# A change to a kernel

A Trainium2 kernel in raw Bass. Each change is traced through the code before it is run; then its result is given, and at the end why.

## The inputs

From the reference program:

~~~python
kernel_name = 'mk_adaln_attn_ffn_d1_seqx_r2_7b9f08'
~~~

The reference program's inputs, by name, type and shape:

~~~text
x: float32 [64, 128, 512]
cond_1024: float32 [64, 512]
L0_cond_W_z: float32 [512, 512]
L0_cond_U_z: float32 [512, 512]
L0_cond_C_z: float32 [512, 512]
L0_cond_b_z: float32 [512]
L0_cond_W_r: float32 [512, 512]
L0_cond_U_r: float32 [512, 512]
L0_cond_C_r: float32 [512, 512]
L0_cond_b_r: float32 [512]
L0_cond_W: float32 [512, 512]
L0_cond_U: float32 [512, 512]
L0_cond_C: float32 [512, 512]
L0_cond_b: float32 [512]
L0_attn_W: float32 [512, 512]
L0_attn_bias: float32 [512]
L0_cond2_weight: float32 [512, 512]
L0_ffn_W_r: float32 [512, 512]
L0_ffn_W_k: float32 [512, 512]
L0_ffn_W_v: float32 [512, 512]
L0_ffn_mu_r: float32 [512]
L0_ffn_mu_k: float32 [512]
~~~

## The kernel

This version passes the check below.

~~~python
from contextlib import ExitStack
import numpy as np
import concourse.bass as bass
from concourse import mybir
F32 = mybir.dt.float32
F32R = mybir.dt.float32r
F16 = mybir.dt.float16
U32 = mybir.dt.uint32
ALU = mybir.AluOpType
ACT = mybir.ActivationFunctionType
AX_X = mybir.AxisListType.X
RMAX = bass.bass_isa.ReduceOp.max
P = 128
B, T, D = 64, 128, 512
KT = D // P
STEPS = 4
WINDOWS = T // STEPS
N = STEPS * B
HALF = KT // 2
STATE_SCALE = 2.0 ** 14
WEIGHT_TOP = 2.0 ** 14
TINY = 2.0 ** -90
EXPONENT = 0x7F800000
PASSES = ((0, 0), (0, 1), (1, 0))
EPS = 1e-08
YS_SCALE = float(np.float32(1.0) / np.sqrt(np.float32(D)))
W16 = ["attn", "u_r", "u_z", "u_h"]
W32 = ["cond", "key", "gate", "value", "w_r", "w_z", "w_h"]
WC = ["c_z", "c_r", "c_h"]
SLOT_OF = {"c_z": 0, "w_z": 2, "c_h": 1, "w_h": 3, "c_r": 2, "u_r": 4, "w_r": 3, "u_z": 2, "u_h": 4,
           "attn": 3, "cond": 2, "cond_sq": 2, "gate": 4, "value": 4, "key": 2}
SPLIT_ORDER = ["w_z", "w_h", "u_r", "w_r", "u_z", "u_h", "cond", "gate", "attn", "value", "key"]
LOW_BY = {"dve": ["w_z", "u_r", "u_z", "u_h", "attn"],
          "pool": ["w_h", "w_r", "cond", "gate", "value", "key"]}
MAX_ORDER = [n for n in SPLIT_ORDER if n in W16]
B_R, B_Z, B_H, MU_R, MU_K = range(5)
NVEC = 5
PRODUCTS = ["attn", "hproj", "cond", "key", "gate", "value", "rproj", "zproj"]
def gru_ffn_kernel(nc, x, weights, small, bias_row, out):
    ctx = ExitStack()
    with ctx:
        def sb(name, shape, dt=F32):
            return ctx.enter_context(nc.sbuf_tensor(name, shape, dt))
        def sem(name):
            return ctx.enter_context(nc.semaphore(name))
        def psum(name, shape):
            return ctx.enter_context(nc.psum_tensor(name, shape, F32))
        wt = {n: sb("w_" + n, [P, 2, KT, D], F32R) for n in W32}
        wt |= {n: sb("w_" + n, [P, 2, KT, D], F16) for n in W16}
        x_parts = sb("x_parts", [P, 2, KT, N], F32R)
        with nc.sbuf_tensor("stage_ab", [P, 2, KT, D], F32) as stage_ab:
            pass
        a_parts = sb("a_parts", [P, 2, KT, N], F32R)
        b_parts = sb("b_parts", [P, 2, KT, N], F32R)
        hist = sb("hist", [P, 2, KT, STEPS, B], F16)
        rh_parts = sb("rh_parts", [P, 2, KT, B], F16)
        YW = (STEPS + 1) * B
        scratch = sb("scratch", [P, 5 * KT * N + KT * YW])
        bufs = scratch[:, 0:5 * KT * N].rearrange("p (i k n) -> p i k n", i=5, k=KT)
        rproj, zproj, x2, raw, hproj = (bufs[:, i] for i in range(5))
        yy = scratch[:, 5 * KT * N:5 * KT * N + KT * YW].rearrange("p (k n) -> p k n", k=KT)
        y_now = yy[:, :, B:YW]
        y_shift = yy[:, :, 0:N]
        def rows(first):
            return scratch[:, first * KT * N:first * KT * N + KT * D].rearrange("p (k m) -> p k m", k=KT)
        slots = [rows(0), rows(4), stage_ab[:, 0], stage_ab[:, 1], rows(2)]
        x_next = scratch[:, 5 * KT * N:6 * KT * N].rearrange("p (k n) -> p k n", k=KT)
        ysq = scratch[:, 6 * KT * N:6 * KT * N + KT * B].rearrange("p (k b) -> p k b", k=KT)
        dinv, dtmp = (stage_ab[:, 1, i, 0:KT * B].rearrange("p (k b) -> p k b", k=KT) for i in range(2))
        work = sb("work", [P, 4 * KT * B])
        rg, zg, hc, state = (work[:, i * KT * B:(i + 1) * KT * B].rearrange("p (k b) -> p k b", k=KT)
                             for i in range(4))
        kept = rg
        bias_in, bias_sum = work[0:1, 0:D], work[0:1, D:2 * D]
        cond_v = {n: sb("v_" + n, [P, KT, B]) for n in WC}
        ys = sb("ys", [P, KT, B])
        demod = sb("demod", [P, KT, B])
        vec = sb("vec", [P, NVEC, KT])
        rest = sb("rest", [P, NVEC, KT])
        attn_bias = sb("attn_bias", [P, KT])
        wmax = sb("wmax", [P, len(W16)])
        wtop = sb("wtop", [P, len(W16)])
        wpow = sb("wpow", [P, len(W16)])
        wrec = sb("wrec", [P, len(W16)])
        wscale = sb("wscale", [P, len(W16)])
        unscale = sb("unscale", [P, len(W16)])
        zero = sb("zero", [P, 1])
        one = sb("one", [P, 1])
        eps = sb("eps", [P, 1])
        ps_r, ps_z, ps_c = (psum("ps_" + n, [P, 2, KT, B]) for n in "rzc")
        ps_even = [psum(f"ps_even{h}", [P, HALF, N]) for h in range(2)]
        ps_demod = psum("ps_demod", [P, KT, B])
        ps_odd = [psum(f"ps_odd{h}", [P, HALF, N]) for h in range(2)]
        small_in = sem("small_in")
        stage_in = [sem(f"stage_in{i}") for i in range(len(slots))]
        consts_done, bias_done, bias_acc, bias_col = sem("consts_done"), sem("bias_done"), sem("bias_acc"), sem("bias_col")
        cgate_acc, cgate_taken = sem("cgate_acc"), sem("cgate_taken")
        scan_done, sq_done, demod_acc, demod_done = sem("scan_done"), sem("sq_done"), sem("demod_acc"), sem("demod_done")
        ysq_done, root_done = sem("ysq_done"), sem("root_done")
        max_done, top_done, pow_done, scale_done = sem("max_done"), sem("top_done"), sem("pow_done"), sem("scale_done")
        w_hi, w_lo = sem("w_hi"), {e: sem("w_lo_" + e) for e in LOW_BY}
        cleared = sem("cleared")
        r_acc, z_acc, c_acc = sem("r_acc"), sem("z_acc"), sem("c_acc")
        acc = {n: sem(n + "_acc") for n in PRODUCTS}
        taken = {n: sem(n + "_taken") for n in PRODUCTS}
        r_part, z_part, c_part = sem("r_part"), sem("z_part"), sem("c_part")
        r_pre, z_pre, c_pre = sem("r_pre"), sem("z_pre"), sem("c_pre")
        r_sig, z_sig, c_tanh = sem("r_sig"), sem("z_sig"), sem("c_tanh")
        rh_full, rh_hi, rh_ready = sem("rh_full"), sem("rh_hi"), sem("rh_ready")
        zh_done, kept_done, zc_done, state_done = sem("zh_done"), sem("kept_done"), sem("zc_done"), sem("state_done")
        h_hi, h_ready = sem("h_hi"), sem("h_ready")
        x_hi, x_ready = sem("x_hi"), sem("x_ready")
        x2_done, xs_done, xs_hi, xs_ready = sem("x2_done"), sem("xs_done"), sem("xs_hi"), sem("xs_ready")
        prev_k_tile, mix_k, xk_hi, xk_ready = sem("prev_k_tile"), sem("mix_k"), sem("xk_hi"), sem("xk_ready")
        prev_r_tile, mix_r, xr_hi, xr_ready = sem("prev_r_tile"), sem("mix_r"), sem("xr_hi"), sem("xr_ready")
        y_kept = sem("y_kept")
        relu_sq, kact_hi, kact_ready = sem("relu_sq"), sem("kact_hi"), sem("kact_ready")
        out_ready = sem("out_ready")
        raw_in = [sem(f"raw_in{h}") for h in range(2)]
        res_in = [sem(f"res_in{h}") for h in range(2)]
        out_stored = [sem(f"out_stored{h}") for h in range(2)]
        def wait(eng, semaphore, value):
            if not isinstance(value, int) or value > 0:
                eng.wait_ge(semaphore, value)
        def halves(g, h):
            return 2 * g + h + 1
        def steps(g, s):
            return STEPS * g + s + 1
        def products(g, s):
            return STEPS * g + s
        def half(buf, h):
            return buf[:, HALF * h:HALF * h + HALF]
        def over_time(a):
            k = a.shape[1]
            return a.unsqueeze(2).broadcast_to([P, k, STEPS, B])
        def by_time(a):
            return a.rearrange("p k (t b) -> p k t b", t=STEPS)
        def at_step(a, s):
            return a[:, :, s * B:(s + 1) * B]
        def occupants(name):
            names = list(SLOT_OF)
            return [n for n in names[:names.index(name)] if SLOT_OF[n] == SLOT_OF[name]]
        def staged(eng, name):
            loads = [n for n in occupants(name) if n in weights] + [name]
            eng.wait_ge(stage_in[SLOT_OF[name]], 16 * len(loads))
            return slots[SLOT_OF[name]]
        def used_up(eng, name):
            if name in WC:
                eng.wait_ge(cgate_acc, WC.index(name) + 1)
            elif name == "cond_sq":
                eng.wait_ge(demod_acc, 1)
            else:
                low_done(eng, name)
        def low_done(eng, name):
            for e, names in LOW_BY.items():
                if name in names:
                    eng.wait_ge(w_lo[e], names.index(name) + 1)
        def weights_split(eng, name):
            eng.wait_ge(w_hi, SPLIT_ORDER.index(name) + 1)
            low_done(eng, name)
        block = ctx.enter_context(nc.Block())
        @block.sync
        def _(sp):
            def load_raw(g, dst=raw):
                for h in range(2):
                    sp.dma_start(half(dst, h), x[g][:, HALF * h:HALF * h + HALF]).then_inc(raw_in[h], 16)
            def load_res(g):
                for h in range(2):
                    wait(sp, out_stored[h], 16 * g)
                    sp.dma_start(half(x2, h), x[g][:, HALF * h:HALF * h + HALF]).then_inc(res_in[h], 16)
            sp.dma_start(vec[:, :, :], small[:, 0:NVEC * KT]).then_inc(small_in, 16)
            sp.dma_start(ys[:, :, :], small[:, NVEC * KT:NVEC * KT + KT * B]).then_inc(small_in, 16)
            sp.dma_start(bias_in, bias_row).then_inc(small_in, 16)
            load_raw(0)
            for name in weights:
                if name == "u_r":
                    sp.wait_ge(x_ready, halves(0, 1))
                if name == "attn":
                    used_up(sp, "c_h")
                    load_raw(1, x_next)
                if occupants(name):
                    used_up(sp, occupants(name)[-1])
                sp.dma_start(slots[SLOT_OF[name]], weights[name]).then_inc(stage_in[SLOT_OF[name]], 16)
            used_up(sp, "value")
            load_res(0)
            def window(g, gru=True, proj=True):
                if proj:
                    sp.wait_ge(kact_ready, halves(g - 1, 1))
                    load_raw(g + 1)
                for h in range(2):
                    sp.wait_ge(out_ready, halves(g - 1, h))
                    sp.dma_start(out[g - 1][:, HALF * h:HALF * h + HALF], half(x2, h)).then_inc(out_stored[h], 16)
                if gru:
                    load_res(g)
            with sp.Fori(1, WINDOWS - 1) as g:
                window(g)
            window(WINDOWS - 1, proj=False)
            window(WINDOWS, gru=False, proj=False)
            for h in range(2):
                sp.wait_ge(out_stored[h], 16 * WINDOWS)
        @block.tensor
        def _(pe):
            def tile_product(ps_tile, w, data, m, ks, first, last, **group):
                for k in ks:
                    for i, (wp, dp) in enumerate(PASSES):
                        mm = pe.matmul(ps_tile, w[:, wp, k, m * P:(m + 1) * P], data(dp, k),
                                       start=first and k == ks[0] and i == 0,
                                       stop=last and k == ks[-1] and i == len(PASSES) - 1, **group)
                return mm
            def step_product(ps, w, data, done):
                for m in range(KT):
                    rows = slice(m * P, (m + 1) * P)
                    for k in range(KT):
                        pe.matmul(ps[:, :, m], wt[w][:, 0, k, rows], data(slice(0, 2), k), start=k == 0, stop=False)
                        mm = pe.matmul(ps[:, 0, m], wt[w][:, 1, k, rows], data(0, k), start=False, stop=k == KT - 1)
                mm.then_inc(done, 1)
            def reset_product(s):
                step_product(ps_r, "u_r", lambda dp, k: hist[:, dp, k, (s - 1) % STEPS], r_acc)
            def update_product(s):
                step_product(ps_z, "u_z", lambda dp, k: hist[:, dp, k, (s - 1) % STEPS], z_acc)
            def reset_update(g, s):
                pe.wait_ge(h_ready, steps(g, s) - 1)
                reset_product(s)
                update_product(s)
            def candidate(g, s):
                pe.wait_ge(rh_ready, products(g, s))
                step_product(ps_c, "u_h", lambda dp, k: rh_parts[:, dp, k], c_acc)
            def by_rows(name, ps, w, data, m):
                mm = tile_product(ps[m // HALF][:, m % HALF], wt[w], data, m, range(KT), True, True)
                if m % HALF == HALF - 1:
                    mm.then_inc(acc[name], 1)
            def by_cols(name, ps, w, data, k):
                for m in range(KT):
                    mm = tile_product(ps[m // HALF][:, m % HALF], wt[w], data, m, [k],
                                      k == 0 and m % HALF == 0, k == KT - 1, skip_group_check=True)
                    if k == KT - 1 and m % HALF == HALF - 1:
                        mm.then_inc(acc[name], 1)
            def parts(buf):
                return lambda dp, k: buf[:, dp, k]
            def attn(g, ms, gru=True):
                for m in ms:
                    if m % HALF == 0:
                        if gru:
                            pe.wait_ge(taken["rproj"], halves(g, m // HALF))
                        else:
                            pe.wait_ge(taken["gate"], halves(g - 2, m // HALF))
                            wait(pe, h_ready, STEPS * g)
                    by_rows("attn", ps_even, "attn", lambda dp, k: hist[:, dp, k].rearrange("p t b -> p (t b)"), m)
            def hidden_proj(g, ms):
                for m in ms:
                    if m % HALF == 0:
                        wait(pe, taken["zproj"], halves(g, m // HALF))
                    by_rows("hproj", ps_odd, "w_h", parts(x_parts), m)
            def cond(g, ms):
                for m in ms:
                    if m == 0:
                        pe.wait_ge(xs_ready, halves(g - 1, 1))
                    if m % HALF == 0:
                        pe.wait_ge(taken["attn"], halves(g - 1, m // HALF))
                    by_rows("cond", ps_even, "cond", parts(a_parts), m)
            def key(g, ks, gru=True):
                for k in ks:
                    if k == 0:
                        if gru:
                            pe.wait_ge(taken["hproj"], halves(g, 1))
                        else:
                            pe.wait_ge(taken["value"], halves(g - 2, 1))
                    if k % HALF == 0:
                        pe.wait_ge(xk_ready, halves(g - 1, k // HALF))
                    by_cols("key", ps_odd, "key", parts(b_parts), k)
            def gate(g, ks):
                for k in ks:
                    if k == 0:
                        pe.wait_ge(taken["cond"], halves(g - 1, 1))
                    if k % HALF == 0:
                        pe.wait_ge(xr_ready, halves(g - 1, k // HALF))
                    by_cols("gate", ps_even, "gate", parts(x_parts), k)
            def value(g, ks):
                for k in ks:
                    if k == 0:
                        pe.wait_ge(taken["key"], halves(g - 1, 1))
                    if k % HALF == 0:
                        pe.wait_ge(kact_ready, halves(g - 1, k // HALF))
                    by_cols("value", ps_odd, "value", parts(a_parts), k)
            def reset_proj(g, ms, setup=False):
                for m in ms:
                    if m == 0:
                        pe.wait_ge(x_ready, halves(g + 1, 1))
                    if m % HALF == 0 and not setup:
                        pe.wait_ge(taken["gate"], halves(g - 1, m // HALF))
                    if m % HALF == 0 and setup:
                        wait(pe, taken["rproj"], halves(g, m // HALF))
                    by_rows("rproj", ps_even, "w_r", parts(x_parts), m)
            def update_proj(g, ms, setup=False):
                for m in ms:
                    if m % HALF == 0 and not setup:
                        pe.wait_ge(taken["value"], halves(g - 1, m // HALF))
                    if m % HALF == 0 and setup:
                        wait(pe, taken["hproj"], halves(g, m // HALF))
                    by_rows("zproj", ps_odd, "w_z", parts(x_parts), m)
            def window(g, gru=True, proj=True, first=False):
                every = range(KT)
                def ready(name):
                    if first:
                        weights_split(pe, name)
                if gru:
                    reset_update(g, 0)
                ready("attn")
                attn(g, every, gru)
                if gru:
                    hidden_proj(g, every)
                    candidate(g, 0)
                ready("cond")
                cond(g, every)
                if gru:
                    reset_update(g, 1)
                ready("key")
                key(g, range(0, 3), gru)
                if gru:
                    candidate(g, 1)
                key(g, range(3, 4), gru)
                ready("gate")
                gate(g, range(0, 2))
                if gru:
                    reset_update(g, 2)
                gate(g, range(2, 4))
                ready("value")
                value(g, range(0, 1))
                if gru:
                    candidate(g, 2)
                value(g, range(1, 4))
                if gru:
                    reset_update(g, 3)
                if proj:
                    reset_proj(g, every)
                if gru:
                    candidate(g, 3)
                if proj:
                    update_proj(g, every)
            def condition(name, ps):
                w = staged(pe, name)
                for m in range(KT):
                    for k in range(KT):
                        mm = pe.matmul(ps[:, 0, m], w[:, k, m * P:(m + 1) * P], ys[:, k], start=k == 0, stop=k == KT - 1)
                mm.then_inc(cgate_acc, 1)
            pe.wait_ge(consts_done, 4)
            pe.wait_ge(bias_done, 1)
            for m in range(KT):
                mm = pe.matmul(ps_odd[1][:, 0, m:m + 1], bias_sum[:, m * P:(m + 1) * P], one[0:1, :],
                               start=True, stop=True)
            mm.then_inc(bias_acc, 1)
            pe.wait_ge(small_in, 48)
            condition("c_z", ps_z)
            pe.wait_ge(x_ready, halves(0, 1))
            weights_split(pe, "w_z")
            pe.wait_ge(bias_col, 1)
            for m in range(KT):
                by_rows("zproj", ps_odd, "w_z", parts(x_parts), m)
            condition("c_r", ps_r)
            condition("c_h", ps_c)
            weights_split(pe, "w_h")
            hidden_proj(0, range(KT))
            weights_split(pe, "w_r")
            for m in range(KT):
                by_rows("rproj", ps_even, "w_r", parts(x_parts), m)
            pe.wait_ge(cgate_taken, len(WC))
            weights_split(pe, "u_r")
            pe.wait_ge(h_ready, 1)
            reset_product(1)
            weights_split(pe, "u_z")
            update_product(1)
            reset_proj(0, range(KT), setup=True)
            weights_split(pe, "u_h")
            candidate(0, 1)
            update_proj(0, range(0, 2), setup=True)
            reset_update(0, 2)
            update_proj(0, [2], setup=True)
            candidate(0, 2)
            pe.wait_ge(sq_done, 1)
            pe.wait_ge(ysq_done, 2)
            w = slots[SLOT_OF["cond_sq"]]
            for m in range(KT):
                for k in range(KT):
                    mm = pe.matmul(ps_demod[:, m], w[:, k, m * P:(m + 1) * P], ysq[:, k],
                                   start=k == 0, stop=k == KT - 1)
            mm.then_inc(demod_acc, 1)
            reset_update(0, 3)
            candidate(0, 3)
            update_proj(0, [3], setup=True)
            window(1, first=True)
            with pe.Fori(2, WINDOWS - 1) as g:
                window(g)
            window(WINDOWS - 1, proj=False)
            window(WINDOWS, gru=False, proj=False)
        @block.scalar
        def _(act):
            def sigmoid(buf, pre, done, n):
                act.wait_ge(pre, n)
                act.activation(buf, buf, ACT.Sigmoid).then_inc(done, 1)
            def reset_gate(g, s):
                sigmoid(rg, r_pre, r_sig, products(g, s))
            def update_gate(g, s):
                sigmoid(zg, z_pre, z_sig, products(g, s))
            def tanh(g, s):
                act.wait_ge(c_pre, products(g, s))
                act.activation(hc, hc, ACT.Tanh).then_inc(c_tanh, 1)
            def take_attn(q, h):
                if h == 0:
                    wait(act, out_ready, halves(q - 1, 1))
                act.wait_ge(acc["attn"], halves(q, h))
                for m in range(HALF):
                    a = act.activation(y_now[:, HALF * h + m], ps_even[h][:, m], ACT.Identity,
                                       bias=attn_bias[:, HALF * h + m:HALF * h + m + 1],
                                       scale=unscale[:, W16.index("attn"):W16.index("attn") + 1])
                a.then_inc(taken["attn"], 1)
            def split_hi(dst, src, ready, done, q, h):
                act.wait_ge(ready, halves(q, h))
                act.copy(half(dst[:, 0], h), half(src, h)).then_inc(done, 1)
            def prev(q, h, mu, done, last_reader):
                wait(act, last_reader, halves(q, h))
                if last_reader is x_ready:
                    act.wait_ge(taken["cond"], halves(q, h))
                for m in range(HALF * h, HALF * h + HALF):
                    act.mul(raw[:, m], y_shift[:, m], rest[:, mu, m:m + 1]).then_inc(done, 1)
            def keep_last(q):
                act.wait_ge(prev_r_tile, KT * (q + 1))
                act.copy(yy[:, :, 0:B], yy[:, :, N:YW]).then_inc(y_kept, 1)
            def relu(q, h):
                act.wait_ge(acc["key"], halves(q, h))
                act.wait_ge(xr_ready, halves(q, h))
                act.activation(half(raw, h), ps_odd[h][:, :, :], ACT.Relu).then_inc(taken["key"], 1)
            def take_gate(q, h):
                act.wait_ge(y_kept, q + 1)
                act.wait_ge(acc["gate"], halves(q, h))
                act.activation(half(y_now, h), ps_even[h][:, :, :], ACT.Sigmoid).then_inc(taken["gate"], 1)
            def split_x(g, h, setup=False, src=raw):
                act.wait_ge(raw_in[h], 16 * (g + 1))
                if not setup:
                    act.wait_ge(acc["gate"], halves(g - 2, 1))
                elif g > 0:
                    act.wait_ge(acc["rproj"], halves(g - 1, 1))
                act.copy(half(x_parts[:, 0], h), half(src, h)).then_inc(x_hi, 1)
            def window(g, gru=True, proj=True, first=False):
                q = g - 1
                if gru:
                    reset_gate(g, 0)
                    update_gate(g, 0)
                take_attn(q, 0)
                take_attn(q, 1)
                if first:
                    used_up(act, "key")
                split_hi(a_parts, y_now, xs_done, xs_hi, q, 0)
                split_hi(a_parts, y_now, xs_done, xs_hi, q, 1)
                if gru:
                    tanh(g, 0)
                prev(q, 0, MU_K, prev_k_tile, x_ready)
                if first:
                    act.wait_ge(demod_done, 5)
                split_hi(b_parts, raw, mix_k, xk_hi, q, 0)
                prev(q, 1, MU_K, prev_k_tile, x_ready)
                if gru:
                    reset_gate(g, 1)
                split_hi(b_parts, raw, mix_k, xk_hi, q, 1)
                prev(q, 0, MU_R, prev_r_tile, xk_ready)
                if gru:
                    update_gate(g, 1)
                split_hi(x_parts, raw, mix_r, xr_hi, q, 0)
                prev(q, 1, MU_R, prev_r_tile, xk_ready)
                if gru:
                    tanh(g, 1)
                split_hi(x_parts, raw, mix_r, xr_hi, q, 1)
                keep_last(q)
                relu(q, 0)
                relu(q, 1)
                split_hi(a_parts, raw, relu_sq, kact_hi, q, 0)
                split_hi(a_parts, raw, relu_sq, kact_hi, q, 1)
                if gru:
                    reset_gate(g, 2)
                    update_gate(g, 2)
                take_gate(q, 0)
                take_gate(q, 1)
                if gru:
                    tanh(g, 2)
                if proj:
                    split_x(g + 1, 0)
                    split_x(g + 1, 1)
                if gru:
                    reset_gate(g, 3)
                    update_gate(g, 3)
                    tanh(g, 3)
            def split_weight(name):
                w = staged(act, name)
                if name in W16:
                    i = W16.index(name)
                    act.wait_ge(scale_done, 2 * MAX_ORDER.index(name) + 1)
                    act.mul(wt[name][:, 0], w, wscale[:, i:i + 1]).then_inc(w_hi, 1)
                else:
                    act.copy(wt[name][:, 0], w).then_inc(w_hi, 1)
            def condition(name, ps, b):
                act.wait_ge(cgate_acc, WC.index(name) + 1)
                for m in range(KT):
                    a = act.activation(cond_v[name][:, m], ps[:, 0, m], ACT.Identity, bias=vec[:, b, m:m + 1])
                a.then_inc(cgate_taken, 1)
            split_x(0, 0, setup=True)
            split_x(0, 1, setup=True)
            act.wait_ge(small_in, 48)
            act.wait_ge(bias_acc, 1)
            act.copy(attn_bias[:, :], ps_odd[1][:, 0, 0:KT]).then_inc(bias_col, 1)
            split_weight("w_z")
            condition("c_z", ps_z, B_Z)
            split_weight("w_h")
            condition("c_r", ps_r, B_R)
            split_weight("u_r")
            split_weight("w_r")
            condition("c_h", ps_c, B_H)
            act.wait_ge(taken["zproj"], halves(0, 1))
            act.activation(zg, at_step(zproj, 0), ACT.Sigmoid).then_inc(z_sig, 1)
            act.wait_ge(taken["hproj"], halves(0, 1))
            act.activation(hc, at_step(hproj, 0), ACT.Tanh).then_inc(c_tanh, 1)
            split_weight("u_z")
            split_x(1, 0, setup=True, src=x_next)
            split_x(1, 1, setup=True, src=x_next)
            split_weight("u_h")
            reset_gate(0, 1)
            update_gate(0, 1)
            split_weight("cond")
            tanh(0, 1)
            low_done(act, "cond")
            act.activation(slots[SLOT_OF["cond_sq"]], slots[SLOT_OF["cond"]], ACT.Square).then_inc(sq_done, 1)
            reset_gate(0, 2)
            update_gate(0, 2)
            split_weight("gate")
            tanh(0, 2)
            act.wait_ge(demod_acc, 1)
            act.activation(demod[:, :, :], ps_demod[:, :, :], ACT.Sqrt, bias=eps[:, :]).then_inc(root_done, 1)
            reset_gate(0, 3)
            update_gate(0, 3)
            split_weight("attn")
            tanh(0, 3)
            split_weight("value")
            split_weight("key")
            window(1, first=True)
            with act.Fori(2, WINDOWS - 1) as g:
                window(g)
            window(WINDOWS - 1, proj=False)
            window(WINDOWS, gru=False, proj=False)
        @block.gpsimd
        def _(pool):
            def largest(name):
                n, i = MAX_ORDER.index(name), W16.index(name)
                pool.wait_ge(max_done, n + 1)
                pool.partition_all_reduce(wtop[:, i:i + 1], wmax[:, i:i + 1], P, RMAX).then_inc(top_done, 1)
            def split_weight(name):
                w = staged(pool, name)
                pool.wait_ge(w_hi, SPLIT_ORDER.index(name) + 1)
                pool.tensor_tensor(wt[name][:, 1], w, wt[name][:, 0].bitcast(F32), ALU.subtract)\
                    .then_inc(w_lo["pool"], 1)
            def square(q, h):
                pool.wait_ge(taken["key"], halves(q, h))
                pool.tensor_tensor(half(raw, h), half(raw, h), half(raw, h), ALU.mult).then_inc(relu_sq, 1)
            def residual(q, h):
                pool.wait_ge(taken["value"], halves(q, h))
                pool.tensor_tensor(half(x2, h), half(x2, h), half(y_now, h), ALU.add).then_inc(out_ready, 1)
            def split_lo(dst, hi, done, q, h, src=raw):
                pool.wait_ge(hi, halves(q, h))
                pool.tensor_tensor(half(dst[:, 1], h), half(src, h), half(dst[:, 0], h).bitcast(F32), ALU.subtract)\
                    .then_inc(done, 1)
            def keep(g, s):
                n = products(g, s)
                pool.wait_ge(z_sig, steps(g, s))
                pool.wait_ge(rh_ready, n)
                pool.tensor_tensor(kept, zg, state, ALU.mult).then_inc(zh_done, 1)
                pool.wait_ge(zh_done, n)
                pool.tensor_tensor(kept, state, kept, ALU.subtract).then_inc(kept_done, 1)
            def window(g, gru=True):
                q = g - 1
                if gru:
                    keep(g, 0)
                    keep(g, 1)
                split_lo(x_parts, xr_hi, xr_ready, q, 1)
                for h in range(2):
                    square(q, h)
                for h in range(2):
                    split_lo(a_parts, kact_hi, kact_ready, q, h)
                if gru:
                    keep(g, 2)
                if gru:
                    for h in range(2):
                        residual(q, h)
                    keep(g, 3)
            split_weight("w_h")
            largest("u_r")
            split_weight("w_r")
            largest("u_z")
            largest("u_h")
            split_lo(x_parts, x_hi, x_ready, 1, 0, x_next)
            split_lo(x_parts, x_hi, x_ready, 1, 1, x_next)
            keep(0, 1)
            split_weight("cond")
            keep(0, 2)
            split_weight("gate")
            largest("attn")
            keep(0, 3)
            split_weight("value")
            split_weight("key")
            with pool.Fori(1, WINDOWS) as g:
                window(g)
            window(WINDOWS, gru=False)
        @block.vector
        def _(dve):
            def add_projection(dst, ps, w, name, proj, g, s, acc_sem, part, done):
                if s == 0:
                    dve.wait_ge(taken[name], halves(g, 1))
                dve.wait_ge(acc_sem, products(g, s))
                i = W16.index(w)
                dve.scalar_tensor_tensor(dst, ps[:, 1], unscale[:, i:i + 1], at_step(proj, s), ALU.mult, ALU.add)\
                    .then_inc(part, 1)
                dve.wait_ge(part, products(g, s))
                dve.scalar_tensor_tensor(dst, ps[:, 0], unscale[:, i:i + 1], dst, ALU.mult, ALU.add).then_inc(done, 1)
            def reset_pre(g, s):
                add_projection(rg, ps_r, "u_r", "rproj", rproj, g, s, r_acc, r_part, r_pre)
            def reset_mul(g, s):
                dve.wait_ge(r_sig, products(g, s))
                dve.tensor_tensor(rg, rg, state, ALU.mult).then_inc(rh_full, 1)
            def reset_split(g, s):
                n = products(g, s)
                dve.wait_ge(rh_full, n)
                dve.tensor_copy(rh_parts[:, 0], rg).then_inc(rh_hi, 1)
                dve.wait_ge(rh_hi, n)
                dve.tensor_tensor(rh_parts[:, 1], rg, rh_parts[:, 0], ALU.subtract).then_inc(rh_ready, 1)
            def reset(g, s):
                reset_pre(g, s)
                reset_mul(g, s)
                reset_split(g, s)
            def update(g, s):
                add_projection(zg, ps_z, "u_z", "zproj", zproj, g, s, z_acc, z_part, z_pre)
            def candidate_pre(g, s):
                add_projection(hc, ps_c, "u_h", "hproj", hproj, g, s, c_acc, c_part, c_pre)
            def blend(g, s):
                n = steps(g, s)
                dve.wait_ge(c_tanh, n)
                dve.tensor_tensor(hc, hc, zg, ALU.mult).then_inc(zc_done, 1)
                dve.wait_ge(zc_done, n)
                dve.wait_ge(kept_done, products(g, s))
                dve.scalar_tensor_tensor(state, hc, STATE_SCALE, kept, ALU.mult, ALU.add).then_inc(state_done, 1)
                split_state(s, n)
            def split_state(s, n):
                dve.wait_ge(state_done, n)
                dve.tensor_copy(hist[:, 0, :, s], state).then_inc(h_hi, 1)
                dve.wait_ge(h_hi, n)
                dve.tensor_tensor(hist[:, 1, :, s], state, hist[:, 0, :, s], ALU.subtract).then_inc(h_ready, 1)
            def new_state(g, s):
                candidate_pre(g, s)
                blend(g, s)
            def take_proj(name, g, h, dst, ps, v):
                dve.wait_ge(acc[name], halves(g, h))
                dve.tensor_tensor(by_time(half(dst, h)), by_time(ps[h]), over_time(half(cond_v[v], h)), ALU.add)\
                    .then_inc(taken[name], 1)
            def take_rproj(g, h):
                take_proj("rproj", g, h, rproj, ps_even, "c_r")
            def take_zproj(g, h):
                take_proj("zproj", g, h, zproj, ps_odd, "c_z")
            def take_hproj(g, h):
                take_proj("hproj", g, h, hproj, ps_odd, "c_h")
            def split_lo(dst, src, hi, done, q, h):
                dve.wait_ge(hi, halves(q, h))
                dve.tensor_tensor(half(dst[:, 1], h), half(src, h), half(dst[:, 0], h).bitcast(F32), ALU.subtract)\
                    .then_inc(done, 1)
            def style(q, h):
                dve.wait_ge(taken["attn"], halves(q, h))
                dve.wait_ge(res_in[h], 16 * (q + 1))
                dve.tensor_tensor(half(x2, h), half(x2, h), half(y_now, h), ALU.add).then_inc(x2_done, 1)
                dve.wait_ge(x2_done, halves(q, h))
                dve.tensor_tensor(by_time(half(y_now, h)), by_time(half(x2, h)), over_time(half(ys, h)), ALU.mult)\
                    .then_inc(xs_done, 1)
            def take_cond(q, h):
                dve.wait_ge(acc["cond"], halves(q, h))
                dve.tensor_tensor(by_time(half(y_now, h)), by_time(ps_even[h]), over_time(half(demod, h)), ALU.mult)\
                    .then_inc(taken["cond"], 1)
            def mix(q, h, mu, prev_tile, done):
                dve.wait_ge(taken["cond"], halves(q, h))
                for m in range(HALF * h, HALF * h + HALF):
                    dve.wait_ge(prev_tile, KT * q + m + 1)
                    d = dve.scalar_tensor_tensor(raw[:, m], y_now[:, m], vec[:, mu, m:m + 1], raw[:, m],
                                                 ALU.mult, ALU.add)
                d.then_inc(done, 1)
            def take_value(q, h):
                dve.wait_ge(acc["value"], halves(q, h))
                dve.wait_ge(taken["gate"], halves(q, h))
                dve.tensor_tensor(half(y_now, h), half(y_now, h), ps_odd[h][:, :, :], ALU.mult)\
                    .then_inc(taken["value"], 1)
            def residual(q, h):
                dve.wait_ge(taken["value"], halves(q, h))
                dve.tensor_tensor(half(x2, h), half(x2, h), half(y_now, h), ALU.add).then_inc(out_ready, 1)
            def demodulation():
                used_up(dve, "attn")
                dve.wait_ge(root_done, 1)
                dve.reciprocal(dinv, demod[:, :, :]).then_inc(demod_done, 1)
                dve.wait_ge(demod_done, 1)
                dve.tensor_tensor(dtmp, dinv, dinv, ALU.mult).then_inc(demod_done, 1)
                dve.wait_ge(demod_done, 2)
                dve.scalar_tensor_tensor(dtmp, ps_demod[:, :, :], EPS, dtmp, ALU.add, ALU.mult).then_inc(demod_done, 1)
                dve.wait_ge(demod_done, 3)
                dve.tensor_scalar(dtmp, dtmp, -0.5, 1.5, ALU.mult, ALU.add).then_inc(demod_done, 1)
                dve.wait_ge(demod_done, 4)
                dve.tensor_tensor(demod[:, :, :], dinv, dtmp, ALU.mult).then_inc(demod_done, 1)
                dve.wait_ge(demod_done, 5)
            def window(g, gru=True, proj=True, first=False):
                q = g - 1
                if gru:
                    reset(g, 0)
                    update(g, 0)
                if first:
                    demodulation()
                style(q, 0)
                style(q, 1)
                split_lo(a_parts, y_now, xs_hi, xs_ready, q, 0)
                split_lo(a_parts, y_now, xs_hi, xs_ready, q, 1)
                if gru:
                    take_hproj(g, 0)
                    take_hproj(g, 1)
                    new_state(g, 0)
                take_cond(q, 0)
                mix(q, 0, MU_K, prev_k_tile, mix_k)
                take_cond(q, 1)
                split_lo(b_parts, raw, xk_hi, xk_ready, q, 0)
                if gru:
                    reset_pre(g, 1)
                mix(q, 1, MU_K, prev_k_tile, mix_k)
                if gru:
                    reset_mul(g, 1)
                split_lo(b_parts, raw, xk_hi, xk_ready, q, 1)
                if gru:
                    reset_split(g, 1)
                mix(q, 0, MU_R, prev_r_tile, mix_r)
                if gru:
                    update(g, 1)
                split_lo(x_parts, raw, xr_hi, xr_ready, q, 0)
                if gru:
                    candidate_pre(g, 1)
                mix(q, 1, MU_R, prev_r_tile, mix_r)
                if gru:
                    blend(g, 1)
                if gru:
                    reset(g, 2)
                    update(g, 2)
                    new_state(g, 2)
                if proj:
                    split_lo(x_parts, raw, x_hi, x_ready, g + 1, 0)
                    split_lo(x_parts, raw, x_hi, x_ready, g + 1, 1)
                for h in range(2):
                    take_value(q, h)
                    if not gru:
                        residual(q, h)
                if gru:
                    reset(g, 3)
                    update(g, 3)
                if proj:
                    take_rproj(g + 1, 0)
                    take_rproj(g + 1, 1)
                if gru:
                    new_state(g, 3)
                if proj:
                    take_zproj(g + 1, 0)
                    take_zproj(g + 1, 1)
            def largest(name):
                i = W16.index(name)
                dve.tensor_reduce(wmax[:, i:i + 1], staged(dve, name).rearrange("p k m -> p (k m)"), AX_X, ALU.max,
                                  apply_absolute_value=True).then_inc(max_done, 1)
            def scale(name):
                i, n = W16.index(name), MAX_ORDER.index(name)
                dve.wait_ge(top_done, n + 1)
                dve.tensor_scalar(wtop[:, i:i + 1], wtop[:, i:i + 1], TINY, None, ALU.max).then_inc(pow_done, 1)
                dve.wait_ge(pow_done, 3 * n + 1)
                dve.tensor_scalar(wpow[:, i:i + 1].bitcast(U32), wtop[:, i:i + 1].bitcast(U32), EXPONENT, None,
                                  ALU.bitwise_and).then_inc(pow_done, 1)
                dve.wait_ge(pow_done, 3 * n + 2)
                dve.reciprocal(wrec[:, i:i + 1], wpow[:, i:i + 1]).then_inc(pow_done, 1)
                dve.wait_ge(pow_done, 3 * n + 3)
                dve.tensor_scalar(wscale[:, i:i + 1], wrec[:, i:i + 1], WEIGHT_TOP, None, ALU.mult).then_inc(scale_done, 1)
                dve.tensor_scalar(unscale[:, i:i + 1], wpow[:, i:i + 1], 1.0 / (WEIGHT_TOP * STATE_SCALE), None,
                                  ALU.mult).then_inc(scale_done, 1)
            def split_weight(name):
                w, w_split = staged(dve, name), wt[name]
                dve.wait_ge(w_hi, SPLIT_ORDER.index(name) + 1)
                if name in W16:
                    i = W16.index(name)
                    dve.wait_ge(scale_done, 2 * MAX_ORDER.index(name) + 2)
                    dve.scalar_tensor_tensor(w_split[:, 1].rearrange("p k m -> p (k m)"),
                                             w.rearrange("p k m -> p (k m)"), wscale[:, i:i + 1],
                                             w_split[:, 0].rearrange("p k m -> p (k m)"), ALU.mult, ALU.subtract)\
                        .then_inc(w_lo["dve"], 1)
                else:
                    dve.tensor_tensor(w_split[:, 1], w, w_split[:, 0].bitcast(F32), ALU.subtract).then_inc(w_lo["dve"], 1)
            dve.memset(zero[:, :], 0.0).then_inc(consts_done, 1)
            dve.memset(one[:, :], 1.0).then_inc(consts_done, 1)
            dve.memset(eps[:, :], EPS).then_inc(consts_done, 1)
            dve.wait_ge(small_in, 48)
            dve.tensor_scalar(rest[:, :, :], vec[:, :, :], -1.0, 1.0, ALU.mult, ALU.add).then_inc(consts_done, 1)
            dve.wait_ge(consts_done, 1)
            dve.tensor_tensor_scan(bias_sum, zero[0:1, :].broadcast_to([1, D]), bias_in, 0.0, ALU.add, ALU.add)\
                .then_inc(bias_done, 1)
            split_lo(x_parts, raw, x_hi, x_ready, 0, 0)
            split_lo(x_parts, raw, x_hi, x_ready, 0, 1)
            split_weight("w_z")
            dve.wait_ge(cgate_taken, WC.index("c_z") + 1)
            take_zproj(0, 0)
            take_zproj(0, 1)
            largest("u_r")
            scale("u_r")
            split_weight("u_r")
            largest("u_z")
            dve.wait_ge(cgate_taken, WC.index("c_h") + 1)
            take_hproj(0, 0)
            scale("u_z")
            take_hproj(0, 1)
            dve.tensor_scalar(ys[:, :, :], ys[:, :, :], YS_SCALE, None, ALU.mult).then_inc(ysq_done, 1)
            dve.wait_ge(ysq_done, 1)
            dve.tensor_tensor(ysq, ys[:, :, :], ys[:, :, :], ALU.mult).then_inc(ysq_done, 1)
            dve.wait_ge(z_sig, 1)
            dve.wait_ge(c_tanh, 1)
            dve.tensor_tensor(hc, hc, zg, ALU.mult).then_inc(zc_done, 1)
            dve.wait_ge(zc_done, 1)
            dve.tensor_scalar(state, hc, STATE_SCALE, None, ALU.mult).then_inc(state_done, 1)
            split_state(0, 1)
            largest("u_h")
            split_weight("u_z")
            scale("u_h")
            take_rproj(0, 0)
            take_rproj(0, 1)
            dve.wait_ge(taken["rproj"], halves(0, 1))
            reset(0, 1)
            split_weight("u_h")
            update(0, 1)
            w = staged(dve, "attn")
            for k in range(KT):
                dve.tensor_tensor_scan(w[:, k], zero[:, :].broadcast_to([P, D]), w[:, k], 0.0, ALU.add, ALU.add)\
                    .then_inc(scan_done, 1)
                if k == KT - 2:
                    new_state(0, 1)
            reset(0, 2)
            update(0, 2)
            new_state(0, 2)
            dve.wait_ge(scan_done, KT)
            largest("attn")
            reset(0, 3)
            update(0, 3)
            scale("attn")
            take_rproj(1, 0)
            take_rproj(1, 1)
            new_state(0, 3)
            split_weight("attn")
            take_zproj(1, 0)
            take_zproj(1, 1)
            dve.memset(yy[:, :, 0:B], 0.0).then_inc(cleared, 1)
            dve.wait_ge(cleared, 1)
            window(1, first=True)
            with dve.Fori(2, WINDOWS - 1) as g:
                window(g)
            window(WINDOWS - 1, proj=False)
            window(WINDOWS, gru=False, proj=False)
def kernel(**inputs):
    import concourse.bacc as bacc
    from concourse.bass_utils import run_bass_kernel_spmd as run
    f32 = {n: np.ascontiguousarray(a) for n, a in inputs.items()}
    def weight(name, turned=False):
        a = f32[name].T if turned else f32[name]
        return np.ascontiguousarray(a.reshape(KT, P, D).transpose(1, 0, 2))
    def columns(a):
        return a.reshape(KT, P, -1).transpose(1, 0, 2).reshape(P, -1)
    arrays = {
        "x": np.ascontiguousarray(f32["x"].reshape(B, WINDOWS, STEPS, KT, P).transpose(1, 4, 3, 2, 0).reshape(WINDOWS, P, KT, N)),
        "small": np.ascontiguousarray(np.concatenate(
            [columns(f32[n]) for n in ("L0_cond_b_r", "L0_cond_b_z", "L0_cond_b", "L0_ffn_mu_r", "L0_ffn_mu_k")]
            + [columns(f32["cond_1024"].T)], axis=1)),
        "bias_row": f32["L0_attn_bias"].reshape(1, D),
    }
    sources = {
        "c_r": ("L0_cond_C_r",), "c_z": ("L0_cond_C_z",), "c_h": ("L0_cond_C",),
        "u_r": ("L0_cond_U_r",), "u_z": ("L0_cond_U_z",), "u_h": ("L0_cond_U",),
        "w_r": ("L0_cond_W_r",), "w_z": ("L0_cond_W_z",), "w_h": ("L0_cond_W",),
        "cond": ("L0_cond2_weight",), "attn": ("L0_attn_W", True),
        "key": ("L0_ffn_W_k", True), "gate": ("L0_ffn_W_r", True), "value": ("L0_ffn_W_v", True),
    }
    for name, source in sources.items():
        arrays["raw_" + name] = weight(*source)
    nc = bacc.Bacc("TRN2", target_bir_lowering=False, num_devices=1)
    sources = {n: sources[n] for n in SLOT_OF if n in sources}
    dram = {n: nc.dram_tensor(n, a.shape, F32, kind="ExternalInput").ap() for n, a in arrays.items()}
    out = nc.dram_tensor("out", (WINDOWS, P, KT, N), F32, kind="ExternalOutput").ap()
    gru_ffn_kernel(nc, dram["x"], {n: dram["raw_" + n] for n in sources}, dram["small"], dram["bias_row"], out)
    r = run(nc, [arrays], core_ids=[0])
    y = np.asarray(r.results[0]["out"]).reshape(WINDOWS, P, KT, STEPS, B)
    return np.ascontiguousarray(y.transpose(4, 0, 3, 2, 1)).reshape(B, T, D)
~~~

## The check

Each version is built for the chip and then run in the instruction-level simulator with its race detector on. The run must end, and the outputs must be finite and agree with the reference within bounds. A version can fail by a data race, a semaphore race, a deadlock, NaN or inf, wrong values, a read of memory that it has not written, or a refusal by the build. The simulator fills memory that was never written with NaN and refuses most reads of bytes that still belong to an earlier tile.

## Change 1, to the kernel above

~~~diff
--- before.py
+++ after.py
@@ -258,6 +258,13 @@
                     if m % HALF == 0:
                         pe.wait_ge(taken["attn"], halves(g - 1, m // HALF))
                     by_rows("cond", ps_even, "cond", parts(a_parts), m)
+            def cond_by_cols(g):
+                for k in range(KT):
+                    if k == 0:
+                        pe.wait_ge(taken["attn"], halves(g - 1, 1))
+                    if k % HALF == 0:
+                        pe.wait_ge(xs_ready, halves(g - 1, k // HALF))
+                    by_cols("cond", ps_even, "cond", parts(a_parts), k)
             def key(g, ks, gru=True):
                 for k in ks:
                     if k == 0:
@@ -311,7 +318,10 @@
                     hidden_proj(g, every)
                     candidate(g, 0)
                 ready("cond")
-                cond(g, every)
+                if gru:
+                    cond(g, every)
+                else:
+                    cond_by_cols(g)
                 if gru:
                     reset_update(g, 1)
                 ready("key")
@@ -328,13 +338,15 @@
                 value(g, range(0, 1))
                 if gru:
                     candidate(g, 2)
-                value(g, range(1, 4))
+                value(g, range(1, 4) if proj or not gru else range(1, 3))
                 if gru:
                     reset_update(g, 3)
                 if proj:
                     reset_proj(g, every)
                 if gru:
                     candidate(g, 3)
+                if gru and not proj:
+                    value(g, range(3, 4))
                 if proj:
                     update_proj(g, every)
             def condition(name, ps):
@@ -446,10 +458,13 @@
                     reset_gate(g, 0)
                     update_gate(g, 0)
                 take_attn(q, 0)
+                if not gru:
+                    split_hi(a_parts, y_now, xs_done, xs_hi, q, 0)
                 take_attn(q, 1)
                 if first:
                     used_up(act, "key")
-                split_hi(a_parts, y_now, xs_done, xs_hi, q, 0)
+                if gru:
+                    split_hi(a_parts, y_now, xs_done, xs_hi, q, 0)
                 split_hi(a_parts, y_now, xs_done, xs_hi, q, 1)
                 if gru:
                     tanh(g, 0)
@@ -713,8 +728,11 @@
                 if first:
                     demodulation()
                 style(q, 0)
+                if not gru:
+                    split_lo(a_parts, y_now, xs_hi, xs_ready, q, 0)
                 style(q, 1)
-                split_lo(a_parts, y_now, xs_hi, xs_ready, q, 0)
+                if gru:
+                    split_lo(a_parts, y_now, xs_hi, xs_ready, q, 0)
                 split_lo(a_parts, y_now, xs_hi, xs_ready, q, 1)
                 if gru:
                     take_hproj(g, 0)
@@ -748,10 +766,13 @@
                 if proj:
                     split_lo(x_parts, raw, x_hi, x_ready, g + 1, 0)
                     split_lo(x_parts, raw, x_hi, x_ready, g + 1, 1)
-                for h in range(2):
-                    take_value(q, h)
+                if proj or not gru:
+                    take_value(q, 0)
                     if not gru:
-                        residual(q, h)
+                        residual(q, 0)
+                    take_value(q, 1)
+                    if not gru:
+                        residual(q, 1)
                 if gru:
                     reset(g, 3)
                     update(g, 3)
@@ -760,6 +781,9 @@
                     take_rproj(g + 1, 1)
                 if gru:
                     new_state(g, 3)
+                if gru and not proj:
+                    take_value(q, 0)
+                    take_value(q, 1)
                 if proj:
                     take_zproj(g + 1, 0)
                     take_zproj(g + 1, 1)
~~~

### Trace

1. The diff, hunk by hunk.
- PE, new `cond_by_cols(g)`: `by_cols` into `ps_even[0..1]` from `a_parts`. It waits on `taken["attn"]` and per half on `xs_ready`.
- PE `window`: `cond` runs when gru, otherwise `cond_by_cols`, so only g=32 changes.
- PE `window`: with gru and no proj (g=31), `value` runs k=1,2 at the old place and k=3 after `candidate(g, 3)`.
- ACT `window`: when not gru (g=32), `split_hi(a_parts, ..., q, 0)` comes before `take_attn(q, 1)`.
- DVE `window`: when not gru, `split_lo(a_parts, ..., q, 0)` comes before `style(q, 1)`.
- DVE `window`: at g=31 both `take_value` calls leave their place and come after `new_state(g, 3)`. The order at g=32 is kept: take 0, residual 0, take 1, residual 1.
- The Pool and SP blocks are untouched.

2. Which windows see what. `WINDOWS` = 128/4 = 32. PE, ACT and DVE run window(1), Fori 2..30, window(31, proj=False) and window(32, gru=False, proj=False). For g=1..30 proj and gru are both true. `value` then runs range(1, 4), `take_value` 0 and 1 stay in place, and the ACT and DVE splits keep their order. These windows issue the earlier instruction sequence.

3. PE at g=31. Does holding the `value` group open across other work harm its partial sums? `value` accumulates in `ps_odd[0]` and `ps_odd[1]`. Between k=2 and k=3 come `reset_update(31, 3)` into `ps_r` and `ps_z`, and `candidate(31, 3)` into `ps_c`. Each of those tensors is 2*4*64 = 512 fp32, one full 2 KiB bank. The Trainium skill's PSUM page says that a starting matmul clears bits only in its own bank and quadrants. The sums in `ps_odd` survive, and `reset_proj` and `update_proj` are absent at g=31. This closes.

4. PE at g=31, waits. `value` k=3 sits in the second half, whose wait `kact_ready >= halves(30, 1)` = 62 was already passed at k=2. `candidate(31, 3)` waits `rh_ready >= products(31, 3)` = 127. DVE gives that in `reset(31, 3)`, which now stands ahead of `take_value`. So `c_acc` reaches 127 and `acc["value"]` reaches 62, and PE itself does not stick there.

5. DVE at g=31, new order at the tail: `reset(31, 3)`, `update(31, 3)`, `new_state(31, 3)`, `take_value(30, 0)`, `take_value(30, 1)`. Inside `new_state`, `blend` has `dve.wait_ge(kept_done, products(g, s))`, that is `kept_done >= 4*31+3` = 127. Who gives the 127th increment?

6. `kept_done` is incremented only by Pool in `keep`. Setup runs keep(0,1), keep(0,2) and keep(0,3), which makes 3. Each window adds 4: after g=1 it is 7, after g=15 it is 63, after g=30 it is 123. In g=31, keep 0, 1 and 2 bring it to 126. Only keep(31, 3) brings 127.

7. Where does keep(31, 3) stand on Pool? `with pool.Fori(1, WINDOWS) as g: window(g)` includes g=31 with the same body: `keep(g, 2)`, then `for h in range(2): residual(q, h)`, then `keep(g, 3)`. `residual(30, 0)` begins with `pool.wait_ge(taken["value"], halves(q, h))`, a wait for 2*30+0+1 = 61.

8. Who raises `taken["value"]` to 61? Its only incrementer is DVE `take_value`. With q=0..29 taken in windows 1..30, it stands at 60. The 61st increment is `take_value(30, 0)`, which the diff now places after `new_state(31, 3)` in DVE program order. A wait on an engine's queue holds the instructions behind it, because the skill gives ScalarE, VectorE and GpSimd strict FIFO queues.

9. The cycle in full: DVE in `blend(31, 3)` needs `kept_done` = 127. Pool gives it after `residual(30, 0)`, which needs `taken["value"]` = 61. DVE gives that only after the same `blend`. Could another path break it? `state_done` and `h_ready` come only from DVE, and no other engine increments `taken["value"]` or `kept_done`. In the old order `take_value(30, h)` preceded `reset(31, 3)`, so Pool passed to keep(31, 3). The cycle stays closed on every schedule.

10. The other engines at that point. PE enters `attn(32)`, where `taken["gate"] >= halves(30, 0)` = 61 is met, and then `wait(pe, h_ready, 128)` never is, since `h_ready` stops at 127. ACT completes `tanh(31, 3)` and reaches `take_attn(31, 0)`, which waits `out_ready >= 62` with `out_ready` at 60. SP waits for 61 on the same semaphore. No engine is left to move.

11. Does anything fail earlier, in the build or in windows 1..30? No new tensor, semaphore, operand type or engine is added. `cond_by_cols` uses the existing `by_cols`, whose columns `m*P:(m+1)*P` and banks `ps_even[m // HALF]` match shapes already used by `gate`. In g=31, `y_now` keeps its gate values until the late `take_value`; `take_attn(31)` on ACT would overwrite them but waits on `out_ready` 62. No race precedes the stop.

12. Window 32 on its own terms. ACT `split_hi` half 0 waits `xs_done` 63, from DVE `style(31, 0)`, which needs only `taken["attn"]` 63 and the residual load. DVE `split_lo` half 0 then waits `xs_hi` 63, already ahead of `take_attn(31, 1)` on ACT. `cond_by_cols` waits for both attention halves, `taken["attn"]` = 64, before starting groups in `ps_even`, and reads k=0,1 after `xs_ready` 63 and k=2,3 after 64. The start flag falls on m=0 and m=2 at k=0, once per bank. This part would be sound, but it is never reached.

13. Weighing. The one fault is the DVE–Pool cycle in window 31, certain on every schedule and met before the altered code of window 32. The forecast is that all engines stop there, with `kept_done` at 126 and `taken["value"]` at 60.

Verdict before the run: it deadlocks (chance of passing: 2 in 100).

### Result

The version deadlocked.

~~~text
DeadlockException: Deadlock detected!
simulate(): machine quiescent with 45 timeline(s) still parked — deadlock:
  core 0 I-142: parked on SemWait { wait: SyncWait { sync_type: semaphore, id: 181, ant_name: Some("out_ready"), wait_mode: sem_ge_imm, wait_value: Some(61), wait_reg: None }, receive_overhead_ns: 0 }
  core 0 I-3126: parked on SemWait { wait: SyncWait { sync_type: semaphore, id: 162, ant_name: Some("h_ready"), wait_mode: sem_ge_imm, wait_value: Some(128), wait_reg: None }, receive_overhead_ns: 29 }
~~~

## Trying a fix

Step 9 found this cycle and step 10 its outcome: SP is parked on `out_ready` 61 and PE on `h_ready` 128, as printed. Pool's `keep(31, 3)` must precede `residual(30, 0)`. Peeling window 31 on Pool keeps the late `take_value` and the loop order of windows 1 to 30.

~~~diff
--- before.py
+++ after.py
@@ -588,5 +588,5 @@
                 pool.wait_ge(zh_done, n)
                 pool.tensor_tensor(kept, state, kept, ALU.subtract).then_inc(kept_done, 1)
-            def window(g, gru=True):
+            def window(g, gru=True, proj=True):
                 q = g - 1
                 if gru:
@@ -601,7 +601,10 @@
                     keep(g, 2)
                 if gru:
+                    if not proj:
+                        keep(g, 3)
                     for h in range(2):
                         residual(q, h)
-                    keep(g, 3)
+                    if proj:
+                        keep(g, 3)
             split_weight("w_h")
             largest("u_r")
@@ -619,6 +622,7 @@
             split_weight("value")
             split_weight("key")
-            with pool.Fori(1, WINDOWS) as g:
+            with pool.Fori(1, WINDOWS - 1) as g:
                 window(g)
+            window(WINDOWS - 1, proj=False)
             window(WINDOWS, gru=False)
         @block.vector
~~~

Pool now raises `kept_done` to 127 before it waits for `taken["value"]` 61, so `blend(31, 3)` ends and both `take_value` calls follow. The residuals then bring `out_ready` to 62. `y_now` stays guarded, because `take_attn(31, 0)` waits for that 62. Counts are unchanged. The remaining risk is window 32; its waits on `xs_done`, `xs_hi`, `xs_ready` and `taken["attn"]` appear complete, so a pass is likely. Chance of passing: 91 in 100.

The patched version passed the check.

The run confirms that `keep(31, 3)` ahead of both residuals ends the stop, and that window 32 passes in its new order; the patched version was not run on a chip. It cures the fault and keeps the whole change. It costs no order that the changed version could use: with `take_value(30, 0)` behind `blend(31, 3)`, Pool's residuals of window 31 could never run before `keep(31, 3)`. "must precede" holds only while DVE keeps both `take_value` calls behind `blend(31, 3)`. By the code, the cycle could also be broken on DVE, with both calls between `candidate_pre(31, 3)` and `blend(31, 3)` and Pool left as it was: PE issues `value` k=3 right after `candidate(31, 3)`, and Pool could then pass its residuals and reach `keep(31, 3)`. That order was not run.

## Why change 1 failed

The rule comes from the code: each engine's program order plus its semaphore counts. A wait may not stand ahead of an increment that its own signaller needs first. Before the change, `take_value` stood ahead of `reset(g, 3)` on DVE, which let Pool through its residuals. The Trainium skill's PSUM page calls the ScalarE, VectorE and GpSimd queues strict FIFO, so a chip would hang too (not run).

The trace in hindsight. Steps 5 to 9 decided it, and step 10 foresaw both printed waits. The trace named no second fault. Step 12's judgement that `cond_by_cols` and the earlier half 0 splits in window 32 are sound is confirmed for the simulator by the patched version, which keeps them. Steps 3 and 4 are borne out as well: the patched version keeps the `value` group open across the other products and still issues k=3 after `candidate(31, 3)`.

To carry over. When a consumer is moved later on one engine, check every wait it now stands behind: if another engine must pass a wait on the consumer's increment before it can signal that wait, the two block each other. Check peeled windows against engines whose loop body was not changed, as Pool's here.
